# Mean square of the gated SSD output: the sum over the two inner blocks moves from elementwise adds into the matmul with ones

A Trainium2 kernel in raw Bass, reviewed for correctness before it was run.

## The reference

~~~python
import numpy as np
import jax
import jax.numpy as jnp
def _softmax(x, axis=-1):
    return jax.nn.softmax(x, axis=axis)
def _gelu(x):
    return jax.nn.gelu(x, approximate=True)
def _silu(x):
    return jax.nn.silu(x)
def _sigmoid(x):
    return jax.nn.sigmoid(x)
def _layernorm(x, axis=-1, eps=1e-05):
    m = jnp.mean(x, axis=axis, keepdims=True)
    v = jnp.var(x, axis=axis, keepdims=True)
    return (x - m) / jnp.sqrt(v + eps)
def _scatter_add(tgt, idx, src, axis=0):
    return tgt.at[idx].add(src)
def _segment_sum(src, seg, n):
    return jax.ops.segment_sum(src, seg, n)
kernel_name = 'mk_hybrid_d1_jaxref_r8_8fa387'
def setup_inputs(seed: int=0):
    np.random.seed(seed)
    _w = jnp.asarray
    def _L0_attn_a_setup():
        import jax, jax.numpy as jnp
        import numpy as np
        B, T, D, C = (8, 256, 128, 128)
        key = jax.random.key(seed)
        ks = jax.random.split(key, 16)
        s = 1.0 / np.sqrt(D)
        so = 1.0 / np.sqrt(C)
        return {'x': jax.random.normal(ks[0], (B, T, D), jnp.float32), 'Wq': jax.random.normal(ks[1], (D, C), jnp.float32) * s, 'bq': jax.random.normal(ks[2], (C,), jnp.float32) * 0.01, 'Wk': jax.random.normal(ks[3], (D, C), jnp.float32) * s, 'bk': jax.random.normal(ks[4], (C,), jnp.float32) * 0.01, 'Wv': jax.random.normal(ks[5], (D, C), jnp.float32) * s, 'bv': jax.random.normal(ks[6], (C,), jnp.float32) * 0.01, 'Wa': jax.random.normal(ks[7], (D, 1), jnp.float32) * s, 'ba': jax.random.normal(ks[8], (1,), jnp.float32) * 0.01, 'Wb': jax.random.normal(ks[9], (D, 1), jnp.float32) * s, 'bb': jax.random.normal(ks[10], (1,), jnp.float32) * 0.01, 'Wg': jax.random.normal(ks[11], (D, C), jnp.float32) * s, 'bg': jax.random.normal(ks[12], (C,), jnp.float32) * 0.01, 'Wo': jax.random.normal(ks[13], (C, D), jnp.float32) * so, 'bo': jax.random.normal(ks[14], (D,), jnp.float32) * 0.01}
    _L0_attn_a_in = _L0_attn_a_setup()
    def _L0_attn_b_setup():
        import jax, jax.numpy as jnp
        import numpy as np
        D_MODEL = 128
        D_STATE = 128
        D_CONV = 4
        HEADDIM = 64
        EXPAND = 2
        NGROUPS = 1
        CHUNK = 32
        D_INNER = EXPAND * D_MODEL
        NHEADS = D_INNER // HEADDIM
        CONV_DIM = D_INNER + 2 * NGROUPS * D_STATE
        D_IN_PROJ = 2 * D_INNER + 2 * NGROUPS * D_STATE + NHEADS
        EPS = 1e-05
        def _causal_dwconv(x, w, b):
            xp = jnp.pad(x, ((0, 0), (D_CONV - 1, 0), (0, 0))).transpose(0, 2, 1)
            y = jax.lax.conv_general_dilated(xp, w[:, None, :], window_strides=(1,), padding='VALID', dimension_numbers=('NCH', 'OIH', 'NCH'), feature_group_count=w.shape[0])
            return y.transpose(0, 2, 1) + b
        def _ssd(x, dt, A, Bm, Cm):
            b, l, h, p = x.shape
            g, n = (Bm.shape[2], Bm.shape[3])
            nc = l // CHUNK
            xc = x.reshape(b, nc, CHUNK, h, p)
            dtc = dt.reshape(b, nc, CHUNK, h)
            Bc = jnp.repeat(Bm.reshape(b, nc, CHUNK, g, n), h // g, axis=3)
            Cc = jnp.repeat(Cm.reshape(b, nc, CHUNK, g, n), h // g, axis=3)
            dA = dtc * A
            dA_cs = jnp.cumsum(dA, axis=2)
            xt = xc * dtc[..., None]
            diff = dA_cs[:, :, :, None, :] - dA_cs[:, :, None, :, :]
            causal = jnp.tril(jnp.ones((CHUNK, CHUNK), bool))[None, None, :, :, None]
            Lmat = jnp.where(causal, jnp.exp(diff), 0.0)
            scores = jnp.einsum('bcihn,bcjhn->bcijh', Cc, Bc) * Lmat
            y_diag = jnp.einsum('bcijh,bcjhp->bcihp', scores, xt)
            decay_states = jnp.exp(dA_cs[:, :, -1:, :] - dA_cs)
            states = jnp.einsum('bcjhn,bcjh,bcjhp->bchpn', Bc, decay_states, xt)
            chunk_decay = jnp.exp(dA_cs[:, :, -1, :])
            def step(s_prev, inp):
                cd, st = inp
                return (cd[:, :, None, None] * s_prev + st, s_prev)
            init = jnp.zeros((b, h, p, n), x.dtype)
            _, prev_states = jax.lax.scan(step, init, (jnp.moveaxis(chunk_decay, 1, 0), jnp.moveaxis(states, 1, 0)))
            prev_states = jnp.moveaxis(prev_states, 0, 1)
            y_off = jnp.einsum('bcihn,bcih,bchpn->bcihp', Cc, jnp.exp(dA_cs), prev_states)
            return (y_diag + y_off).reshape(b, l, h, p)
        key = jax.random.key(seed)
        ks = jax.random.split(key, 9)
        B, L = (1, 512)
        hidden_states = jax.random.normal(ks[0], (B, L, D_MODEL), jnp.float32)
        W_in = jax.random.normal(ks[1], (D_MODEL, D_IN_PROJ), jnp.float32) * D_MODEL ** (-0.5)
        conv_w = jax.random.normal(ks[2], (CONV_DIM, D_CONV), jnp.float32) * D_CONV ** (-0.5)
        conv_b = jnp.zeros((CONV_DIM,), jnp.float32)
        dt = jnp.exp(jax.random.uniform(ks[3], (NHEADS,), jnp.float32) * (np.log(0.1) - np.log(0.001)) + np.log(0.001))
        dt_bias = dt + jnp.log(-jnp.expm1(-dt))
        A_log = jnp.log(jax.random.uniform(ks[4], (NHEADS,), jnp.float32) * 15.0 + 1.0)
        D = jax.random.normal(ks[5], (NHEADS,), jnp.float32)
        norm_w = jnp.ones((D_INNER,), jnp.float32)
        W_out = jax.random.normal(ks[6], (D_INNER, D_MODEL), jnp.float32) * D_INNER ** (-0.5)
        return {'hidden_states': hidden_states, 'W_in': W_in, 'conv_w': conv_w, 'conv_b': conv_b, 'dt_bias': dt_bias, 'A_log': A_log, 'D': D, 'norm_w': norm_w, 'W_out': W_out}
    _L0_attn_b_in = _L0_attn_b_setup()
    def _L0_ffn_setup():
        import jax, jax.numpy as jnp
        import numpy as np
        DIM = 128
        HIDDEN = 384
        SCALE = 1.0 / 127.0
        def _dequant(w_int, dtype):
            return w_int.astype(dtype) * jnp.asarray(SCALE, dtype)
        key = jax.random.key(seed)
        k_x, k_g, k_u, k_d = jax.random.split(key, 4)
        x = jax.random.normal(k_x, (4, 256, DIM), dtype=jnp.float32)
        w_gate = jax.random.randint(k_g, (HIDDEN, DIM), -127, 128, dtype=jnp.int32)
        w_up = jax.random.randint(k_u, (HIDDEN, DIM), -127, 128, dtype=jnp.int32)
        w_down = jax.random.randint(k_d, (DIM, HIDDEN), -127, 128, dtype=jnp.int32)
        return {'x': x, 'w_gate': w_gate, 'w_up': w_up, 'w_down': w_down}
    _L0_ffn_in = _L0_ffn_setup()
    _d = {'L0_attn_a_x': _L0_attn_a_in['x'], 'L0_attn_a_Wq': _L0_attn_a_in['Wq'], 'L0_attn_a_bq': _L0_attn_a_in['bq'], 'L0_attn_a_Wk': _L0_attn_a_in['Wk'], 'L0_attn_a_bk': _L0_attn_a_in['bk'], 'L0_attn_a_Wv': _L0_attn_a_in['Wv'], 'L0_attn_a_bv': _L0_attn_a_in['bv'], 'L0_attn_a_Wa': _L0_attn_a_in['Wa'], 'L0_attn_a_ba': _L0_attn_a_in['ba'], 'L0_attn_a_Wb': _L0_attn_a_in['Wb'], 'L0_attn_a_bb': _L0_attn_a_in['bb'], 'L0_attn_a_Wg': _L0_attn_a_in['Wg'], 'L0_attn_a_bg': _L0_attn_a_in['bg'], 'L0_attn_a_Wo': _L0_attn_a_in['Wo'], 'L0_attn_a_bo': _L0_attn_a_in['bo'], 'L0_attn_b_W_in': _L0_attn_b_in['W_in'], 'L0_attn_b_conv_w': _L0_attn_b_in['conv_w'], 'L0_attn_b_conv_b': _L0_attn_b_in['conv_b'], 'L0_attn_b_dt_bias': _L0_attn_b_in['dt_bias'], 'L0_attn_b_A_log': _L0_attn_b_in['A_log'], 'L0_attn_b_D': _L0_attn_b_in['D'], 'L0_attn_b_norm_w': _L0_attn_b_in['norm_w'], 'L0_attn_b_W_out': _L0_attn_b_in['W_out'], 'L0_ffn_w_gate': _L0_ffn_in['w_gate'], 'L0_ffn_w_up': _L0_ffn_in['w_up'], 'L0_ffn_w_down': _L0_ffn_in['w_down']}
    _x0 = _d['L0_attn_a_x']
    _d['L0_attn_a_x'] = jax.random.normal(jax.random.fold_in(jax.random.key(seed), 1), (32, 256, 128), dtype=_x0.dtype)
    del _x0
    return _d
def reference(L0_attn_a_x, L0_attn_a_Wq, L0_attn_a_bq, L0_attn_a_Wk, L0_attn_a_bk, L0_attn_a_Wv, L0_attn_a_bv, L0_attn_a_Wa, L0_attn_a_ba, L0_attn_a_Wb, L0_attn_a_bb, L0_attn_a_Wg, L0_attn_a_bg, L0_attn_a_Wo, L0_attn_a_bo, L0_attn_b_W_in, L0_attn_b_conv_w, L0_attn_b_conv_b, L0_attn_b_dt_bias, L0_attn_b_A_log, L0_attn_b_D, L0_attn_b_norm_w, L0_attn_b_W_out, L0_ffn_w_gate, L0_ffn_w_up, L0_ffn_w_down):
    def _L0_attn_a_ref(x, Wq, bq, Wk, bk, Wv, bv, Wa, ba, Wb, bb, Wg, bg, Wo, bo):
        import jax, jax.numpy as jnp
        import numpy as np
        B, T, D, C = (8, 256, 128, 128)
        Bn = x.shape[0]
        Cn = Wq.shape[1]
        q = x @ Wq + bq
        k = x @ Wk + bk
        v = x @ Wv + bv
        k = k / jnp.maximum(jnp.linalg.norm(k, axis=-1, keepdims=True), 1e-12)
        alpha = jax.nn.sigmoid(x @ Wa + ba)
        beta = jax.nn.sigmoid(x @ Wb + bb)
        gate = jax.nn.sigmoid(x @ Wg + bg)
        I = jnp.eye(Cn, dtype=x.dtype)
        def step(S, ins):
            q_t, k_t, v_t, a_t, b_t, g_t = ins
            kkT = k_t[:, :, None] * k_t[:, None, :]
            trans = a_t[:, :, None] * (I - b_t[:, :, None] * kkT)
            vkT = v_t[:, :, None] * k_t[:, None, :]
            S = jnp.einsum('bij,bjk->bik', S, trans) + b_t[:, :, None] * vkT
            o = jnp.einsum('bc,bcd->bd', q_t, S) * g_t
            return (S, o)
        tfirst = lambda a: jnp.swapaxes(a, 0, 1)
        S0 = jnp.zeros((Bn, Cn, Cn), x.dtype)
        _, o = jax.lax.scan(step, S0, (tfirst(q), tfirst(k), tfirst(v), tfirst(alpha), tfirst(beta), tfirst(gate)))
        y = jnp.swapaxes(o, 0, 1) @ Wo + bo
        return y
    def _L0_attn_b_ref(hidden_states, W_in, conv_w, conv_b, dt_bias, A_log, D, norm_w, W_out):
        import jax, jax.numpy as jnp
        import numpy as np
        D_MODEL = 128
        D_STATE = 128
        D_CONV = 4
        HEADDIM = 64
        EXPAND = 2
        NGROUPS = 1
        CHUNK = 32
        D_INNER = EXPAND * D_MODEL
        NHEADS = D_INNER // HEADDIM
        CONV_DIM = D_INNER + 2 * NGROUPS * D_STATE
        D_IN_PROJ = 2 * D_INNER + 2 * NGROUPS * D_STATE + NHEADS
        EPS = 1e-05
        def _causal_dwconv(x, w, b):
            xp = jnp.pad(x, ((0, 0), (D_CONV - 1, 0), (0, 0))).transpose(0, 2, 1)
            y = jax.lax.conv_general_dilated(xp, w[:, None, :], window_strides=(1,), padding='VALID', dimension_numbers=('NCH', 'OIH', 'NCH'), feature_group_count=w.shape[0])
            return y.transpose(0, 2, 1) + b
        def _ssd(x, dt, A, Bm, Cm):
            b, l, h, p = x.shape
            g, n = (Bm.shape[2], Bm.shape[3])
            nc = l // CHUNK
            xc = x.reshape(b, nc, CHUNK, h, p)
            dtc = dt.reshape(b, nc, CHUNK, h)
            Bc = jnp.repeat(Bm.reshape(b, nc, CHUNK, g, n), h // g, axis=3)
            Cc = jnp.repeat(Cm.reshape(b, nc, CHUNK, g, n), h // g, axis=3)
            dA = dtc * A
            dA_cs = jnp.cumsum(dA, axis=2)
            xt = xc * dtc[..., None]
            diff = dA_cs[:, :, :, None, :] - dA_cs[:, :, None, :, :]
            causal = jnp.tril(jnp.ones((CHUNK, CHUNK), bool))[None, None, :, :, None]
            Lmat = jnp.where(causal, jnp.exp(diff), 0.0)
            scores = jnp.einsum('bcihn,bcjhn->bcijh', Cc, Bc) * Lmat
            y_diag = jnp.einsum('bcijh,bcjhp->bcihp', scores, xt)
            decay_states = jnp.exp(dA_cs[:, :, -1:, :] - dA_cs)
            states = jnp.einsum('bcjhn,bcjh,bcjhp->bchpn', Bc, decay_states, xt)
            chunk_decay = jnp.exp(dA_cs[:, :, -1, :])
            def step(s_prev, inp):
                cd, st = inp
                return (cd[:, :, None, None] * s_prev + st, s_prev)
            init = jnp.zeros((b, h, p, n), x.dtype)
            _, prev_states = jax.lax.scan(step, init, (jnp.moveaxis(chunk_decay, 1, 0), jnp.moveaxis(states, 1, 0)))
            prev_states = jnp.moveaxis(prev_states, 0, 1)
            y_off = jnp.einsum('bcihn,bcih,bchpn->bcihp', Cc, jnp.exp(dA_cs), prev_states)
            return (y_diag + y_off).reshape(b, l, h, p)
        b, l, _ = hidden_states.shape
        zxbcdt = hidden_states @ W_in
        z = zxbcdt[..., :D_INNER]
        xBC = zxbcdt[..., D_INNER:D_INNER + CONV_DIM]
        dt = zxbcdt[..., D_INNER + CONV_DIM:]
        xBC = jax.nn.silu(_causal_dwconv(xBC, conv_w, conv_b))
        x = xBC[..., :D_INNER].reshape(b, l, NHEADS, HEADDIM)
        Bm = xBC[..., D_INNER:D_INNER + NGROUPS * D_STATE].reshape(b, l, NGROUPS, D_STATE)
        Cm = xBC[..., D_INNER + NGROUPS * D_STATE:].reshape(b, l, NGROUPS, D_STATE)
        dt = jax.nn.softplus(dt + dt_bias)
        A = -jnp.exp(A_log)
        y = _ssd(x, dt, A, Bm, Cm) + x * D[None, None, :, None]
        y = y.reshape(b, l, D_INNER)
        y = y * jax.nn.silu(z)
        y = y * jax.lax.rsqrt(jnp.mean(y * y, axis=-1, keepdims=True) + EPS) * norm_w
        return y @ W_out
    def _L0_ffn_ref(x, w_gate, w_up, w_down):
        import jax, jax.numpy as jnp
        import numpy as np
        DIM = 128
        HIDDEN = 384
        SCALE = 1.0 / 127.0
        def _dequant(w_int, dtype):
            return w_int.astype(dtype) * jnp.asarray(SCALE, dtype)
        wg = _dequant(w_gate, x.dtype)
        wu = _dequant(w_up, x.dtype)
        wd = _dequant(w_down, x.dtype)
        gate = jnp.einsum('bsd,hd->bsh', x, wg)
        up = jnp.einsum('bsd,hd->bsh', x, wu)
        h = jax.nn.silu(gate) * up
        return jnp.einsum('bsh,dh->bsd', h, wd)
    x = L0_attn_a_x
    x = x + _L0_attn_a_ref(_layernorm(x, axis=-1), L0_attn_a_Wq, L0_attn_a_bq, L0_attn_a_Wk, L0_attn_a_bk, L0_attn_a_Wv, L0_attn_a_bv, L0_attn_a_Wa, L0_attn_a_ba, L0_attn_a_Wb, L0_attn_a_bb, L0_attn_a_Wg, L0_attn_a_bg, L0_attn_a_Wo, L0_attn_a_bo)
    x = x + _L0_ffn_ref(_layernorm(x, axis=-1), L0_ffn_w_gate, L0_ffn_w_up, L0_ffn_w_down)
    x = x + _L0_attn_b_ref(_layernorm(x, axis=-1), L0_attn_b_W_in, L0_attn_b_conv_w, L0_attn_b_conv_b, L0_attn_b_dt_bias, L0_attn_b_A_log, L0_attn_b_D, L0_attn_b_norm_w, L0_attn_b_W_out)
    x = x + _L0_ffn_ref(_layernorm(x, axis=-1), L0_ffn_w_gate, L0_ffn_w_up, L0_ffn_w_down)
    return x
_drawn_inputs = setup_inputs
def setup_inputs(seed=0):
    import zlib
    import numpy as np
    out = dict(_drawn_inputs(seed))
    spreads = {'L0_attn_b_conv_b': (0.0, 2.0), 'L0_attn_b_norm_w': (1.0, 0.6)}
    factors = {'L0_attn_a_bq': 8.0,
     'L0_attn_a_bk': 8.0,
     'L0_attn_a_bv': 8.0,
     'L0_attn_a_bg': 28.298,
     'L0_attn_a_bo': 3.485,
     'L0_attn_b_W_in': 8.0,
     'L0_attn_b_conv_w': 8.0,
     'L0_attn_b_dt_bias': 8.0,
     'L0_attn_b_A_log': 24.981,
     'L0_attn_b_D': 64.0,
     'L0_attn_b_W_out': 8.0}
    for name, (base, spread) in spreads.items():
        noise = np.random.default_rng([zlib.crc32(name.encode()), seed]).standard_normal(out[name].shape)
        drawn = base * np.exp(spread * noise) if base else spread * noise
        out[name] = jnp.asarray(drawn.astype(out[name].dtype))
    for name, factor in factors.items():
        out[name] = (out[name] * factor).astype(out[name].dtype)
    return out
~~~

## The kernel before

This version passed the check below.

Parts that the change does not touch are left out, as marked.

~~~python
import concourse.bass as bass
from concourse import mybir
from contextlib import ExitStack
BATCH, SEQ, DIM = 32, 256, 128
HIDDEN = 384
HEADS, HEAD_DIM, STATE = 4, 64, 128
INNER = HEADS * HEAD_DIM
TAPS = 4
CHUNK = 32
PROJ = 2 * INNER + 2 * STATE + HEADS
P = 128
TILES = BATCH * SEQ // P
GROUP_TILES = 4
GROUP = GROUP_TILES * P
STREAMS = 2
PAIRS = TILES // (GROUP_TILES * STREAMS)
PAIR_COLS = STREAMS * GROUP
BATCHES = GROUP // SEQ
SLAB = BATCHES * HEADS * P
TRI = SEQ + P
LEAF = 16
LEAVES = P // LEAF
ROW_PAD = P + 1
SETS = 4
LEVELS = (4, 5)
LAG_INV, LAG_END = 2, 3
KAB = P + 2
XNT_SETS = 8
QUAD = 4
LN_LEAD, DT_LEAD = 7, 6
PAIRS_AHEAD = 3
PIECES = 3
STRIPS = 2
DATA_ROWS = QUAD * STRIPS * PIECES
TINY = 2.0 ** -12
SPLIT = 1.5 * 2.0 ** 15
FLOOR = -128.0
NEVER = -30000.0
FF_BLOCKS = HIDDEN // P
SPLIT_BLOCKS = 2
ACT_TILES = 2
CONV_BLOCKS = (INNER + 2 * STATE) // P
INNER_BLOCKS = INNER // P
PHASES = 4
LN_EPS = 1e-5
RMS_EPS = 1e-5
DEQUANT = 1.0 / 127.0
NARROW = 128.0
def constants():
# ... lines 50 to 66 left out
    def words(one, count):
        return np.ascontiguousarray(np.tile(one.astype(np.float16), (1, count))).view(np.float32)
# ... lines 69 to 73 left out
def build(nc, x_in, Wq, bq, Wk, bk, Wv, bv, Wa, ba, Wb, bb, Wg, bg, Wo, bo,
# ... lines 75 to 77 left out
    ALU, ACT, AX = mybir.AluOpType, mybir.ActivationFunctionType, mybir.AxisListType
    ds = bass.ds
    ctx = ExitStack()
    with ctx:
        def sb(name, shape, dt=f32):
            return ctx.enter_context(nc.sbuf_tensor(name, shape, dt))
        def sem(name):
            return ctx.enter_context(nc.semaphore(name))
# ... lines 86 to 92 left out
        TAB = (4 + len(LEVELS)) * P + LEAF * LEAF
# ... lines 94 to 101 left out
        eps_cols = sb("eps_cols", [P, STREAMS * GROUP_TILES])
        ones_col = sb("ones_col", [P, 1])
        wq_sb, wg_sb, wo_sb = sb("wq_sb", [P, P]), sb("wg_sb", [P, P]), sb("wo_sb", [P, P])
        wkab_sb, wv_sb = sb("wkab_sb", [P, KAB]), sb("wv_sb", [P, P])
# ... lines 106 to 130 left out
        U = range(STREAMS)
# ... lines 132 to 146 left out
        ARENA = 20 * GROUP + 64
# ... lines 148 to 172 left out
        LT_dram = [nc.dram_tensor(f"LT_dram{u}", [GROUP_TILES, ROW_PAD, P], f32).ap() for u in U]
        R_dram = [nc.dram_tensor(f"R_dram{u}", [GROUP_TILES, ROW_PAD, P], f32).ap() for u in U]
# ... lines 175 to 181 left out
        yT = [carve(GROUP) for _ in range(INNER_BLOCKS)]
        ysq = [carve(GROUP) for _ in range(INNER_BLOCKS)]
        ms, rms = carve(GROUP_TILES), carve(GROUP_TILES)
        DT = GROUP_TILES * HEADS
        QCOLS = QUAD * DT
        QROWS = QUAD * BATCHES * HEADS
# ... lines 188 to 198 left out
        pieces_dram = [nc.dram_tensor(f"pieces_dram{k}", [PIECES, QROWS, SEQ], f16).ap() for k in range(2)]
        bank = [[ctx.enter_context(nc.psum_tensor(f"bank{u}_{k}", [P, GROUP], f32)) for k in range(4)]
                for u in U]
        inv_bank, begin_bank, end_bank = bank[0][0:2], [bank[0][2], bank[0][3], bank[1][0]], bank[1][1:4]
        k_and_ab = [begin_bank[0][:, t * KAB:(t + 1) * KAB] for t in range(GROUP_TILES - 1)] + [begin_bank[1][:, 0:KAB]]
        conv_bank, mid_bank, step_bank, y_bank = bank[0][0:2], bank[0][2:4], bank[1][0:2], bank[1][2:4]
        group0_in, group1_in, second_x_in, third_x_in, rest_x_in, x_out = (
            sem(n) for n in ("group0_in", "group1_in", "second_x_in", "third_x_in", "rest_x_in", "x_out"))
# ... lines 207 to 231 left out
        conv_mm, z_mm, xtok_mm, cb_mm, hy_mm, E_mm, dt_mm, conv_init, tap_done, xbc_done, sz_done, xt_done, cb_done = (
            pace(n) for n in ("conv_mm", "z_mm", "xtok_mm", "cb_mm", "hy_mm", "E_mm", "dt_mm", "conv_init", "tap_done",
                              "xbc_done", "sz_done", "xt_done", "cb_done"))
        hgam_done, score_done, ydt_done, yT_done, ysq_done, ysum_done, z_done = (
            pace(n) for n in ("hgam_done", "score_done", "ydt_done", "yT_done", "ysq_done", "ysum_done", "z_done"))
        chain_step, diff_step, split_step, e_done, dAT_mm, rows_set, pieces_out = (
            sem(n) for n in ("chain_step", "diff_step", "split_step", "e_done", "dAT_mm", "rows_set", "pieces_out"))
# ... lines 239 to 244 left out
        K_DMAS, ATTN_DMAS = 6, 8
        LATER_DMAS = 8 + CONV_BLOCKS + INNER_BLOCKS + HEADS
# ... lines 247 to 259 left out
        GROUPS = PAIRS * STREAMS
        TILE_LEAF = LEAF * P + LEAF
        LEAF_STEPS = 2 * (LEAF - 2) + 1
# ... lines 263 to 312 left out
        SSD_HALVES = GROUPS + 2
# ... lines 314 to 334 left out
        SERIES = [1.0 / n for n in range(13, 2, -2)]
        TAPS_ALL = (TAPS - 1) * CONV_BLOCKS
        DT_AT, DA_AT, CSUM_AT, SUM_AT, CHAIN, DIFFS, SPLITS = 15, 16, 17, 19, 19, 6, 6
# ... lines 338 to 469 left out
        def _(pool):
            nc.gpsimd.memset(half_neg[:, :], -0.5).then_inc(consts_set, 1)
            nc.gpsimd.memset(eps_cols[:, :], LN_EPS).then_inc(consts_set, 1)
            nc.gpsimd.memset(ones_col[:, :], 1.0).then_inc(consts_set, 1)
            pool.wait_ge(consts_set, 3)
            def ln_rstd_of(n, k):
                u = k % STREAMS
                pool.wait_ge(mv_done, done(n))
                nc.gpsimd.tensor_tensor(var_eps[u][:, :], mv[u][:, :, 1], eps_cols[:, 0:GROUP_TILES], ALU.add).then_inc(var_done, 1)
                pool.wait_ge(var_done, done(n))
                pool.wait_ge(xn_done, done(n - 2))
                nc.gpsimd.tensor_tensor(rstd[u][:, :], var_eps[u][:, :], half_neg[:, 0:GROUP_TILES], ALU.pow).then_inc(rstd_done, 1)
            def leaf_steps(n, k, first, last):
                V = leaf_grid(leafV[k % 2][:, :])
# ... lines 484 to 500 left out
            def attention_half(b, s, i, e, nxt):
# ... lines 502 to 508 left out
                if e is not None:
# ... lines 510 to 512 left out
                    nc.gpsimd.tensor_tensor(tile4(xb[k % 2]), tile4(x_all[:, at_cols(n)]),
                                            bo_row[:, :].unsqueeze(1).broadcast_to([P, GROUP_TILES, P]),
                                            ALU.add).then_inc(xb_done, 1)
                if nxt is not None:
                    ln_rstd_of(*nxt)
# ... lines 518 to 536 left out
            def pair_ln(run, p):
                n = pair_n(run, p)
                pool.wait_ge(mv_done, done(n + 1))
                nc.gpsimd.tensor_tensor(pair_var[:, :], pair_mv[p % 2][:, :, 1], eps_cols[:, :], ALU.add).then_inc(var_done, STREAMS)
                pool.wait_ge(var_done, done(n + 1))
                pool.wait_ge(xn_done, done(n - 3))
                nc.gpsimd.tensor_tensor(pair_rstd[p % 2][:, :], pair_var[:, :], half_neg[:, :], ALU.pow).then_inc(rstd_done, STREAMS)
            def normalise_rest(run, p, u):
# ... lines 545 to 547 left out
                for t in range(ACT_TILES, GROUP_TILES):
                    at = u * GROUP_TILES + t
                    last = nc.gpsimd.tensor_scalar(xn[u][:, cols(t)], tile_at(p, u, t), pair_rstd[p % 2][:, at:at + 1],
                                                   pair_shift[p % 2][:, at:at + 1], ALU.mult, ALU.add)
                last.then_inc(xn_rest[u], 1)
            def ffn(run, first_rest=lambda: None):
# ... lines 554 to 576 left out
            def diffs(q):
                def turn(n, ins):
                    ins.then_inc(diff_step, 1)
                    if n < DIFFS:
                        pool.wait_ge(diff_step, DIFFS * q + n)
                of_chunk = csum.rearrange("r (c t) -> r c t", t=CHUNK)
                step_of_chunk = dstep.rearrange("r (c t) -> r c t", t=CHUNK)
                pool.wait_ge(chain_step, CHAIN * q + CSUM_AT)
                turn(1, nc.gpsimd.tensor_tensor(step_of_chunk[:, :, 1:CHUNK], of_chunk[:, :, 1:CHUNK],
                                                of_chunk[:, :, 0:CHUNK - 1], ALU.subtract))
                turn(2, nc.gpsimd.tensor_copy(step_of_chunk[:, :, 0:1], of_chunk[:, :, 0:1]))
                turn(3, nc.gpsimd.tensor_scalar(coarse0, dstep, FLOOR, SPLIT, ALU.max, ALU.add))
                turn(4, nc.gpsimd.tensor_scalar(coarse, coarse0, SPLIT, None, ALU.subtract))
                turn(5, nc.gpsimd.tensor_scalar(clamped, dstep, FLOOR, None, ALU.max))
                turn(6, nc.gpsimd.tensor_tensor(fine, clamped, coarse, ALU.subtract))
            def split_sums(q):
                def turn(n, ins):
                    ins.then_inc(split_step, 1)
                    if n < SPLITS:
                        pool.wait_ge(split_step, SPLITS * q + n)
                pool.wait_ge(pieces_out, 16 * q)
                pool.wait_ge(chain_step, CHAIN * q + SUM_AT)
                turn(1, nc.gpsimd.tensor_copy(pieces[:, 0, :], Dhi))
                turn(2, nc.gpsimd.tensor_tensor(rest, Dhi, pieces[:, 0, :], ALU.subtract))
                turn(3, nc.gpsimd.tensor_tensor(rest, rest, Dlo, ALU.add))
                turn(4, nc.gpsimd.tensor_copy(pieces[:, 1, :], rest))
                turn(5, nc.gpsimd.tensor_tensor(rest, rest, pieces[:, 1, :], ALU.subtract))
                turn(6, nc.gpsimd.tensor_scalar(pieces[:, 2, :], rest, 1.0 / TINY, None, ALU.mult))
            def space_half(b, e, f, x, turn, d, diff_q, split_q):
                if f is not None:
                    gated_y(f, 1)
                if x is not None:
                    ln_rstd_of(*x)
                if f is not None:
                    pool.wait_ge(ysq_done, done(INNER_BLOCKS * f + 1))
                    nc.gpsimd.tensor_tensor(ysq[0][f % 2], ysq[0][f % 2], ysq[1][f % 2], ALU.add).then_inc(ysum_done, 1)
                if e is not None:
                    score_of(e, 0)
                if f is not None:
                    pool.wait_ge(ms_done, done(f))
                    pool.wait_ge(x_done, past(2 * GROUPS + f - 2))
                    nc.gpsimd.tensor_tensor(rms[f % 2], ms[f % 2], half_neg[:, 0:GROUP_TILES], ALU.pow).then_inc(rms_done, 1)
                if e is not None:
                    score_of(e, 1)
                    score_of(e, 2)
                    score_of(e, 3)
                if diff_q is not None:
                    diffs(diff_q)
                if split_q is not None:
                    split_sums(split_q)
                if e is not None and e < GROUPS - 1:
                    gated_y(e, 0)
            def root_of_last():
                pool.wait_ge(ms_done, done(GROUPS - 1))
                pool.wait_ge(x_done, past(3 * GROUPS - 3))
                nc.gpsimd.tensor_tensor(rms[(GROUPS - 1) % 2], ms[(GROUPS - 1) % 2], half_neg[:, 0:GROUP_TILES],
                                        ALU.pow).then_inc(rms_done, 1)
            for p in range(1, 1 + PAIRS_AHEAD):
                for u in U:
                    normalise_rest(0, PAIRS + p, u)
                if p < PAIRS_AHEAD:
                    pair_ln(0, PAIRS + p + 1)
            diffs(0)
            for h in range(1, SSD_HALVES - 1):
                space_half(*ssd_half(h), quad_at(h, 2), quad_at(h, 3))
            ffn(1, root_of_last)
        @block.scalar
        def _(act):
# ... lines 645 to 797 left out
            def square_y(f, r):
                act.wait_ge(yT_done, done(INNER_BLOCKS * f + r))
                act.wait_ge(ms_mm, past(f - 2))
                nc.scalar.activation(ysq[r][f % 2], yT[r][f % 2], ACT.Square).then_inc(ysq_done, 1)
            def decay_of(e, h, batch):
                act.wait_ge(E_mm, done(decay_at(e, h, batch)))
# ... lines 804 to 882 left out
        def _(dve):
# ... lines 884 to 926 left out
            def attention_half(b, s, i, e, nxt):
                if nxt is not None:
                    stats_at(*nxt)
                if b is not None:
                    n, k = b
                    dve.wait_ge(k_mm, done(n))
                    for part, dst, bias in ((slice(P, KAB), ablog, bab_row), (slice(0, P), kb, bk_row)):
                        three = begin_bank[0][:, 0:3 * KAB].rearrange("p (t c) -> p t c", c=KAB)[:, :, part]
                        nc.vector.tensor_tensor(tile4(dst[k % 2])[:, 3, :], k_and_ab[3][:, part], bias[:, :], ALU.add)
                        last = nc.vector.tensor_tensor(tile4(dst[k % 2])[:, 0:3, :], three,
                                                       bias[:, :].unsqueeze(1).broadcast_to([P, 3, part.stop - part.start]),
                                                       ALU.add)
                        last.then_inc(ablog_done if dst is ablog else kb_done, 1)
                if nxt is not None:
# ... lines 941 to 946 left out
                if b is not None:
                    n, k = b
                    dve.wait_ge(ksq_done, done(n))
                    nc.vector.tensor_reduce(kss[k % 2], tile4(ksq[k % 2]), AX.X, ALU.add).then_inc(kss_done, 1)
                    dve.wait_ge(kss_done, done(n))
                    nc.vector.tensor_scalar(kss[k % 2], kss[k % 2], 1e-24, None, ALU.max).then_inc(kmax_done, 1)
                if i is not None:
# ... lines 954 to 956 left out
                    nc.vector.tensor_tensor(tile4(vtok[k % 2]), tile4(begin_bank[2][:, :]), per_tile(bv_row[:, :]),
                                            ALU.add).then_inc(v_done, 1)
                if e is not None:
                    n, k = e
# ... lines 961 to 968 left out
                if b is not None:
# ... lines 970 to 976 left out
                    for batch in range(BATCHES):
                        for c in range(2):
                            last = nc.vector.tensor_tensor_scan(
                                gam[k][:, strip(batch, c)], begin_bank[1][:, batch * SEQ + c * P:(batch + 1) * SEQ],
                                eye_zero[:, 0:SEQ - c * P], 0.0, ALU.mult, ALU.add)
                    last.then_inc(gam_done, 1)
                if e is not None:
# ... lines 984 to 1004 left out
                if s is not None:
# ... lines 1006 to 1008 left out
                    nc.vector.scalar_tensor_tensor(leaf_grid(leafR[k % 2][:, :]), V, -1.0, eye2,
                                                   ALU.mult, ALU.add).then_inc(leaf_done, 1)
                if i is not None:
                    n, k = i
# ... lines 1013 to 1017 left out
                if e is not None:
# ... lines 1019 to 1021 left out
                    nc.vector.tensor_tensor(x_all[:, at_cols(n)], end_bank[0][:, :], xb[k % 2],
                                            ALU.add).then_inc(x_done, 1)
            def ahead(h):
                if h == 1:
# ... lines 1026 to 1045 left out
            ahead(GROUPS + LAG_END - 1)
            def attention_end(part):
                n = GROUPS - 1
                k = n % SETS
                if part == 0:
                    dve.wait_ge(corr_mm, done(n))
                    second = tile4(vtok[k % 2])[:, 1:GROUP_TILES:2, :]
                    nc.vector.tensor_tensor(second, second,
                                            end_bank[1][:, 0:BATCHES * P].rearrange("p (b c) -> p b c", c=P),
                                            ALU.subtract).then_inc(v1_done, 1)
                elif part == 1:
                    dve.wait_ge(PT_mm, done(n))
                    dve.wait_ge(OT_mm, done(n - 2))
                    gated(PT_strip, PT[k % 2], k, end_bank).then_inc(PT_done, 1)
                elif part == 2:
                    dve.wait_ge(OT_mm, done(n))
                    dve.wait_ge(g_done, done(n))
                    dve.wait_ge(y_mm, done(n - 2))
                    nc.vector.tensor_tensor(og[k % 2], end_bank[2][:, :], gT[k % 2], ALU.mult).then_inc(og_done, 1)
                elif part == 4:
                    dve.wait_ge(y_mm, done(n))
                    dve.wait_ge(xb_done, done(n))
                    nc.vector.tensor_tensor(x_all[:, at_cols(n)], end_bank[0][:, :], xb[k % 2],
                                            ALU.add).then_inc(x_done, 1)
                    weights_ready()
            def pair_stats(run, p, u):
# ... lines 1072 to 1085 left out
            def ffn(run, last_group, at_end):
# ... lines 1087 to 1091 left out
                def add_residual(u, i):
                    dve.wait_ge(down_mm, upto(i + PAIRS * run + 1, u))
                    nc.vector.scalar_tensor_tensor(x_all[:, group_cols(i, u)], bank[u][3][:, :], DEQUANT,
                                                   x_all[:, group_cols(i, u)], ALU.mult, ALU.add).then_inc(x_done, 1)
                def ffn_half(u, i, prev):
                    n = FF_BLOCKS * (i + PAIRS * run)
# ... lines 1098 to 1109 left out
                    if u == 0:
                        pair_shifts(run, i + 1)
                        low_x(i, 1)
                    elif i + 1 < PAIRS:
                        low_x(i + 1, 0)
                    if first:
# ... lines 1116 to 1154 left out
            def add_residual(e):
                dve.wait_ge(out_mm, done(e))
                dve.wait_ge(rms_done, done(e))
                for t in range(GROUP_TILES):
                    xs = x_all[:, e * GROUP + t * P:e * GROUP + (t + 1) * P]
                    last = nc.vector.scalar_tensor_tensor(xs, y_bank[0][:, cols(t)], rms[e % 2][:, t:t + 1], xs,
                                                          ALU.mult, ALU.add)
                last.then_inc(x_done, 1)
            def with_bias(d, groups=1):
# ... lines 1164 to 1166 left out
                nc.vector.tensor_tensor(
                    biased.rearrange("p (t h) -> p t h", h=HEADS), psum.rearrange("p (t h) -> p t h", h=HEADS),
                    dtb_row[:, :].unsqueeze(1).broadcast_to([P, groups * GROUP_TILES, HEADS]), ALU.add).then_inc(z_done, groups)
            def chained(q, at, ins):
                ins.then_inc(chain_step, 1)
# ... lines 1172 to 1179 left out
            def softplus_middle(q):
                at = 2
                dve.wait_ge(e_done, q + 1)
                at = chained(q, at, nc.vector.tensor_scalar(den_dt[:, :], e_dt[:, :], 2.0, None, ALU.add))
                prior(q, at)
                at = chained(q, at, nc.vector.reciprocal(rec_dt[:, :], den_dt[:, :]))
# ... lines 1186 to 1191 left out
            def softplus_series(q, first, last):
                at = 7 + first
                for c in SERIES[first:last]:
                    prior(q, at)
                    at = chained(q, at, nc.vector.scalar_tensor_tensor(acc_dt[:, :], acc_dt[:, :], c, w2_dt[:, :],
                                                                       ALU.add, ALU.mult))
            def softplus_end(q):
                at = 13
                prior(q, at)
                at = chained(q, at, nc.vector.scalar_tensor_tensor(acc_dt[:, :], acc_dt[:, :], 1.0, w_dt[:, :], ALU.add, ALU.mult))
                prior(q, at)
                at = chained(q, at, nc.vector.scalar_tensor_tensor(dt_dt[q % 2][:, :], acc_dt[:, :], 2.0, relu_dt[:, :],
                                                                   ALU.mult, ALU.add))
                assert at == DT_AT
                prior(q, at)
# ... lines 1207 to 1211 left out
            def chunk_sums(q):
# ... lines 1213 to 1215 left out
                for c in range(2):
                    last = nc.vector.tensor_tensor_scan(csum[:, cols(c)], keep[0:QROWS, :], mid_bank[1][0:QROWS, cols(c)], 0.0,
                                                        ALU.mult, ALU.add)
                last.then_inc(chain_step, 1)
            def running_sums(q):
                every = ones_col[0:QROWS, :].broadcast_to([QROWS, SEQ])
                dve.wait_ge(diff_step, DIFFS * (q + 1))
                if q > 0:
                    dve.wait_ge(split_step, SPLITS * q)
                at = CSUM_AT
                at = chained(q, at, nc.vector.tensor_tensor_scan(Dhi, every, coarse, 0.0, ALU.mult, ALU.add))
                at = chained(q, at, nc.vector.tensor_tensor_scan(Dlo, every, fine, 0.0, ALU.mult, ALU.add))
                assert at == SUM_AT
            def split_first():
# ... lines 1230 to 1235 left out
                turn(2, nc.vector.tensor_tensor(rest, Dhi, pieces[:, 0, :], ALU.subtract))
                turn(3, nc.vector.tensor_tensor(rest, rest, Dlo, ALU.add))
                turn(4, nc.vector.tensor_copy(pieces[:, 1, :], rest))
                turn(5, nc.vector.tensor_tensor(rest, rest, pieces[:, 1, :], ALU.subtract))
                turn(6, nc.vector.tensor_scalar(pieces[:, 2, :], rest, 1.0 / TINY, None, ALU.mult))
            def taps(b, r):
                src_of = conv_bank[r % 2][:, :].rearrange("p (b t) -> p b t", t=SEQ)
                acc_of = xbc[r][b % 2].rearrange("p (b t) -> p b t", t=SEQ)
                for s in range(1, TAPS):
# ... lines 1245 to 1248 left out
                    nc.vector.scalar_tensor_tensor(acc_of[:, :, s:SEQ], src_of[:, :, 0:SEQ - s], convw_sb[:, r, TAPS - 1 - s:TAPS - s],
                                                   acc_of[:, :, s:SEQ], ALU.mult, ALU.add).then_inc(tap_done, 1)
            def skip(e, r):
                dve.wait_ge(hy_mm, done(INNER_BLOCKS * e + r))
                dve.wait_ge(out_mm, past(e - 2))
                nc.vector.scalar_tensor_tensor(yT[r][e % 2], xbc[r][e % 2], skip_col[:, r:r + 1], y_bank[r][:, :],
                                               ALU.mult, ALU.add).then_inc(ydt_done, 1)
            def times_dt(b, r):
                dve.wait_ge(xtok_mm, done(token_at(b, r)))
                dve.wait_ge(hy_mm, past(INNER_BLOCKS * (b - 2) + r))
                dve.wait_ge(chain_step, CHAIN * (b // QUAD) + DT_AT)
                by_head = "p (t h c) -> p t h c"
                dt = dt_dt[b // QUAD % 2][:, quad_cols(b)].rearrange("p (t h) -> p t h", h=HEADS)[:, :, 2 * r:2 * r + 2]
                nc.vector.tensor_tensor(
                    xt[b % 2].rearrange(by_head, t=GROUP_TILES, h=HEADS)[:, :, 2 * r:2 * r + 2, :],
                    mid_bank[r][:, :].rearrange(by_head, t=GROUP_TILES, h=2),
                    dt.unsqueeze(3).broadcast_to([P, GROUP_TILES, 2, HEAD_DIM]), ALU.mult).then_inc(xt_done, 1)
            def mean_square(f):
                dve.wait_ge(ms_mm, done(f))
                dve.wait_ge(rms_done, past(f - 2))
                nc.vector.tensor_scalar(ms[f % 2], y_bank[1][:, 0:GROUP_TILES], 1.0 / INNER, RMS_EPS,
                                        ALU.mult, ALU.add).then_inc(ms_done, 1)
            def gated_last(r):
                g = GROUPS - 1
                dve.wait_ge(ydt_done, done(INNER_BLOCKS * g + r))
                dve.wait_ge(sz_done, done(turned_pair(g, r)))
                dve.wait_ge(yT_done, done(INNER_BLOCKS * g - 1 + r))
                nc.vector.tensor_tensor(yT[r][g % 2], yT[r][g % 2], siluz[r][g % 2], ALU.mult).then_inc(yT_done, 1)
            def last_group(part):
                g = GROUPS - 1
                if part == 0:
                    add_residual(g - 1)
                elif part == 1:
                    skip(g, 0)
                    gated_last(0)
                elif part == 2:
                    skip(g, 1)
                    gated_last(1)
                elif part == 3:
                    dve.wait_ge(ysq_done, done(INNER_BLOCKS * g + 1))
                    nc.vector.tensor_tensor(ysq[0][g % 2], ysq[0][g % 2], ysq[1][g % 2], ALU.add).then_inc(ysum_done, 1)
                elif part == 4:
                    mean_square(g)
                else:
                    add_residual(g)
            def space_half(b, e, f, x, turn, d, quads):
                begin_q, chunk_q, sums_q = quads
                if x is not None:
                    stats_at(*x)
                if d is not None:
                    with_bias(d)
                if b is not None:
                    taps(b, 0)
                if chunk_q is not None:
                    softplus_series(chunk_q, 3, 6)
                    softplus_end(chunk_q)
                if x is not None:
                    shift_at(*x)
                if b is not None:
                    taps(b, 1)
                if chunk_q is not None:
                    chunk_sums(chunk_q)
                if e is not None:
                    times_dt(e, 0)
                if f is not None:
                    mean_square(f)
                if sums_q is not None:
                    running_sums(sums_q)
                if b is not None:
                    taps(b, 2)
                if f is not None and b is not None:
# ... lines 1320 to 1357 left out
        def _(pe):
# ... lines 1359 to 1528 left out
            in_order(attention_half, ahead, GROUPS + LAG_END - 1)
            def attention_end(part):
                n = GROUPS - 1
                k = n % SETS
                if part is None:
                    pe.wait_ge(R6_done, done(n))
                    pe.wait_ge(v_done, done(n))
# ... lines 1536 to 1548 left out
                    for t in range(BATCHES):
                        nc.tensor.transpose(end_bank[2][:, cols(2 * t)], w0tok[k % 2][:, cols(t)], ident)
                elif part == 0:
                    pe.wait_ge(v1_done, done(n))
                    for t in range(1, GROUP_TILES, 2):
                        last = mm(end_bank[2][:, cols(t)], vtok[k % 2][:, cols(t)], Rm[k % 2][:, cols(t)], start=True, stop=True)
                    last.then_inc(WT_mm, 1)
                    pe.wait_ge(ffT_done, 6)
                elif part == 1:
                    pe.wait_ge(WT_done, done(n))
                    pe.wait_ge(q_done, done(n))
# ... lines 1560 to 1563 left out
                    last.then_inc(PT_mm, 1)
                elif part == 2:
                    pe.wait_ge(PT_done, done(n))
                    for t in range(BATCHES):
# ... lines 1568 to 1587 left out
            def ffn_of(run, exact16, last_group):
                phase = 2 * run + 1
                def gate_up(u, i, j):
# ... lines 1591 to 1597 left out
                    if j == 0:
                        pe.wait_ge(xl_done[u], x_parts(run, i, u))
                        pe.wait_ge(silu_done[u], nth(n))
                        pe.wait_ge(hid_done[u], nth(n))
                    elif j == 1:
                        pe.wait_ge(x_done, upto(it, u))
                    else:
# ... lines 1605 to 1679 left out
                to = step_bank[batch]
                at = batch * HEADS + h
                pe.wait_ge(hgam_done, past(decay_at(e, h, batch) - BATCHES))
                mm(to[:, 0:TRI], from_slab[side][j][:, at * P:(at + 1) * P], to_rows[side][:, at * TRI:(at + 1) * TRI],
                   start=True, stop=False)
                mm(to[:, 0:TRI].rearrange("p (s c) -> p s c", c=P)[:, 0:3:2, :], ident16[:, :],
                   never16[:, :].rearrange("p (s c) -> p s c", c=P), start=False, stop=True).then_inc(E_mm, 1)
            def head_outputs(e, r):
                pe.wait_ge(score_done, done(HEADS * e + 2 * r + 1))
                x_of = tile4(xt[e % 2])
                for batch in range(BATCHES):
                    for c in range(2):
                        for k in range(2):
                            h = 2 * r + k
                            last = mm(y_bank[r][k * HEAD_DIM:(k + 1) * HEAD_DIM, batch * SEQ + c * P:(batch + 1) * SEQ],
                                      x_of[:, 2 * batch + c, h * HEAD_DIM:(h + 1) * HEAD_DIM], score[h][:, strip(batch, c)],
                                      start=(c == 0), stop=(c == 1))
                last.then_inc(hy_mm, 1)
            def token_major(g, r):
                pe.wait_ge(xbc_done, done(xbc_at(g, r)))
                for t in range(GROUP_TILES):
                    last = nc.tensor.transpose(mid_bank[r][:, cols(t)], xbc[r][g % 2][:, cols(t)], ident)
                last.then_inc(xtok_mm, 1)
            def products(e, batch):
                pe.wait_ge(xbc_done, done(xbc_at(e, 3)))
                for c in range(2):
                    last = mm(mid_bank[batch][:, c * SEQ:c * SEQ + SEQ - c * P], xbc[2][e % 2][:, cols(2 * batch + c)],
                              xbc[3][e % 2][:, batch * SEQ + c * P:(batch + 1) * SEQ], start=True, stop=True)
                last.then_inc(cb_mm, 1)
            def mean_squares(f):
                pe.wait_ge(ysum_done, done(f))
                pe.wait_ge(ydt_done, done(INNER_BLOCKS * f + 1))
                for t in range(GROUP_TILES):
                    last = mm(y_bank[1][:, t:t + 1], ysq[0][f % 2][:, cols(t)], ones_col[:, :], start=True, stop=True)
                last.then_inc(ms_mm, 1)
            def out_of(f):
                pe.wait_ge(yT_done, done(INNER_BLOCKS * f + 1))
                for t in range(GROUP_TILES):
                    for r in range(INNER_BLOCKS):
                        last = mm(y_bank[0][:, cols(t)], yT[r][f % 2][:, cols(t)], wout_sb[:, r, :],
                                  start=(r == 0), stop=(r == INNER_BLOCKS - 1))
                last.then_inc(out_mm, 1)
            def last_group(part):
                f = GROUPS - 1
                if part == 0:
                    pe.wait_ge(x_done, past(2 * GROUPS + f - 1))
                    pe.wait_ge(xt_done, done(token_at(f, 0)))
                    head_outputs(f, 0)
                elif part == 1:
                    pe.wait_ge(ms_done, past(f - 1))
                    head_outputs(f, 1)
                elif part == 2:
                    out_of(f)
                else:
                    mean_squares(f)
            def space_half(b, e, f, x, turn, d, rows_q):
                if e is not None:
                    pe.wait_ge(xt_done, past(token_at(e - 1, 0)))
                    gate(e, 0)
                if b is not None:
                    pe.wait_ge(xnT_done, done(2 * GROUPS + b))
                    conv(b, 0)
                if f is not None:
                    pe.wait_ge(x_done, past(2 * GROUPS + f - 1))
# ... lines 1744 to 1774 left out
                    if turn is not None:
                        pe.wait_ge(xnT_done, done(turn[0]))
                    pe.wait_ge(sz_done, done(turned_pair(e, 0)))
                    products(e, 0)
                    if e == 0:
                        quad_landed(e)
                        log_decay(e, 0, 1)
                        log_decay(e, 0, 0)
                        log_decay(e, 1, 1)
                        log_decay(e, 1, 0)
                    log_decay(e, 2, 1)
                if rows_q is not None:
                    pe.wait_ge(cb_done, done(turned_pair(e, 1)))
                    steps_to_rows(rows_q)
                    conv(b, 2)
                    pe.wait_ge(chain_step, CHAIN * rows_q + CSUM_AT)
                    gate(b, 1)
                elif b is not None:
                    if e is not None:
                        pe.wait_ge(cb_done, done(turned_pair(e, 1)))
                    else:
                        pe.wait_ge(z_done, done(d))
                    gate(b, 1)
                    conv(b, 2)
                if e is not None:
                    log_decay(e, 2, 0)
                    pe.wait_ge(cb_done, done(turned_pair(e, 0)))
                    token_major(e, 0)
                    log_decay(e, 3, 1)
                if f is not None:
                    pe.wait_ge(ysum_done, done(f))
                    pe.wait_ge(ydt_done, done(INNER_BLOCKS * f + 1))
                    for t in range(GROUP_TILES):
                        last = mm(y_bank[1][:, t:t + 1], ysq[0][f % 2][:, cols(t)], ones_col[:, :], start=True, stop=True)
                    last.then_inc(ms_mm, 1)
                if e is not None:
                    log_decay(e, 3, 0)
                if b is not None:
                    conv(b, 3)
                if f is not None:
                    pe.wait_ge(yT_done, done(INNER_BLOCKS * f + 1))
                    for t in range(GROUP_TILES):
                        for r in range(INNER_BLOCKS):
                            last = mm(y_bank[0][:, cols(t)], yT[r][f % 2][:, cols(t)], wout_sb[:, r, :],
                                      start=(r == 0), stop=(r == INNER_BLOCKS - 1))
                    last.then_inc(out_mm, 1)
            def turn_ahead(g):
                pe.wait_ge(xn_rest[g % STREAMS], nth(PAIRS + g // STREAMS))
                if g >= 2 * STREAMS:
                    pe.wait_ge(xnT_done, done(2 * GROUPS + g - STREAMS))
                transposes_of(2 * GROUPS + g, g, (mid_bank, step_bank)[g % 2][0])
            of_token(1)
            turn_ahead(2)
            turn_ahead(3)
            of_token(2)
            of_token(3)
            conv(0, 0)
            turn_ahead(4)
            turn_ahead(5)
            conv(0, 1)
            pe.wait_ge(z_done, done(QUAD - 1))
            steps_to_rows(0)
            turn_ahead(6)
            conv(0, 2)
# ... lines 1839 to 1853 left out
_INS = ['L0_attn_a_x', 'L0_attn_a_Wq', 'L0_attn_a_bq', 'L0_attn_a_Wk', 'L0_attn_a_bk', 'L0_attn_a_Wv', 'L0_attn_a_bv',
# ... lines 1855 to 1857 left out
def kernel(**inputs):
# ... lines 1859 to 1864 left out
    for name in _INS:
        a = _np.ascontiguousarray(inputs[name])
        arrays[f"in_{name}"] = a
        args.append(nc.dram_tensor(f"in_{name}", a.shape, _mybir.dt.from_np(a.dtype), kind="ExternalInput").ap())
    table = constants()
    arrays["in_tables"] = table
    args.append(nc.dram_tensor("in_tables", table.shape, _mybir.dt.float32, kind="ExternalInput").ap())
    out = nc.dram_tensor("out", (BATCH, SEQ, DIM), _mybir.dt.float32, kind="ExternalOutput").ap()
# ... lines 1873 to 1876 left out
~~~

## The change

The RMS norm in the state-space phase needs the sum of squares over 256 inner channels, held as two 128-partition blocks `ysq[0]` and `ysq[1]`. Earlier, an elementwise add (GpSimd in the steady loop, VectorE for the last group) merged the blocks before a matmul against `ones_col`. Now TensorE takes both blocks directly and accumulates them in PSUM with `start=(r == 0)` and `stop=(r == INNER_BLOCKS - 1)`. This removes a full-width add per group and one hop through `ysum_done`, so TensorE waits on `ysq_done` itself.

~~~diff
--- before.py
+++ after.py
@@ -606,11 +606,8 @@
                 if f is not None:
                     gated_y(f, 1)
                 if x is not None:
                     ln_rstd_of(*x)
-                if f is not None:
-                    pool.wait_ge(ysq_done, done(INNER_BLOCKS * f + 1))
-                    nc.gpsimd.tensor_tensor(ysq[0][f % 2], ysq[0][f % 2], ysq[1][f % 2], ALU.add).then_inc(ysum_done, 1)
                 if e is not None:
                     score_of(e, 0)
                 if f is not None:
                     pool.wait_ge(ms_done, done(f))
@@ -1283,11 +1280,8 @@
                     gated_last(0)
                 elif part == 2:
                     skip(g, 1)
                     gated_last(1)
-                elif part == 3:
-                    dve.wait_ge(ysq_done, done(INNER_BLOCKS * g + 1))
-                    nc.vector.tensor_tensor(ysq[0][g % 2], ysq[0][g % 2], ysq[1][g % 2], ALU.add).then_inc(ysum_done, 1)
                 elif part == 4:
                     mean_square(g)
                 else:
                     add_residual(g)
@@ -1706,12 +1700,14 @@
                     last = mm(mid_bank[batch][:, c * SEQ:c * SEQ + SEQ - c * P], xbc[2][e % 2][:, cols(2 * batch + c)],
                               xbc[3][e % 2][:, batch * SEQ + c * P:(batch + 1) * SEQ], start=True, stop=True)
                 last.then_inc(cb_mm, 1)
             def mean_squares(f):
-                pe.wait_ge(ysum_done, done(f))
+                pe.wait_ge(ysq_done, done(INNER_BLOCKS * f + 1))
                 pe.wait_ge(ydt_done, done(INNER_BLOCKS * f + 1))
                 for t in range(GROUP_TILES):
-                    last = mm(y_bank[1][:, t:t + 1], ysq[0][f % 2][:, cols(t)], ones_col[:, :], start=True, stop=True)
+                    for r in range(INNER_BLOCKS):
+                        last = mm(y_bank[1][:, t:t + 1], ysq[r][f % 2][:, cols(t)], ones_col[:, :],
+                                  start=(r == 0), stop=(r == INNER_BLOCKS - 1))
                 last.then_inc(ms_mm, 1)
             def out_of(f):
                 pe.wait_ge(yT_done, done(INNER_BLOCKS * f + 1))
                 for t in range(GROUP_TILES):
@@ -1801,12 +1797,14 @@
                     pe.wait_ge(cb_done, done(turned_pair(e, 0)))
                     token_major(e, 0)
                     log_decay(e, 3, 1)
                 if f is not None:
-                    pe.wait_ge(ysum_done, done(f))
+                    pe.wait_ge(ysq_done, done(INNER_BLOCKS * f + 1))
                     pe.wait_ge(ydt_done, done(INNER_BLOCKS * f + 1))
                     for t in range(GROUP_TILES):
-                        last = mm(y_bank[1][:, t:t + 1], ysq[0][f % 2][:, cols(t)], ones_col[:, :], start=True, stop=True)
+                        for r in range(INNER_BLOCKS):
+                            last = mm(y_bank[1][:, t:t + 1], ysq[r][f % 2][:, cols(t)], ones_col[:, :],
+                                      start=(r == 0), stop=(r == INNER_BLOCKS - 1))
                     last.then_inc(ms_mm, 1)
                 if e is not None:
                     log_decay(e, 3, 0)
                 if b is not None:
~~~

## The check

The check is the build for the chip, then a run in the instruction-level simulator with its race detector on. The run must end, and the outputs must be finite and agree with the reference within bounds. The ways it can end:

A. it passes
B. a data race: two accesses to the same memory (SBUF, PSUM or DRAM) that nothing orders, a PSUM bank conflict among them
C. a semaphore race: a wait that different increments can meet, or an increment or clear that is not ordered with a wait and can change what the wait sees
D. deadlock or hang: instructions wait on each other for ever, whether the build finds the cycle, the simulator stops, or the run times out
E. NaN or inf turns up in an output or on the way
F. wrong values: finite, but they differ from the reference by more than the check allows
G. a read of memory that was never written or still holds another tile's data, or an access out of bounds
H. the build refuses the kernel: no space, an operand or instruction that the hardware rules do not allow, or a check of the builder such as low-precision accumulation
I. the chip stops the program with an error

## The review, before the run

**PSUM accumulation.** Each column `y_bank[1][:, t:t + 1]` gets a start matmul and then a stop matmul, back to back. The next column's start clears the written-bits of the whole bank over those quadrants (Trainium skill, "PSUM — Partial Sum Buffer"). By then the previous column is complete, and its data stays. `out_of` already uses the same pattern on `y_bank[0]`. Safe.

**`ysq` write to read.** ScalarE writes both blocks and increments `ysq_done`. TensorE now waits `ysq_done, done(INNER_BLOCKS * f + 1)`, the same threshold GpSimd used before. ScalarE squares block 0 and then block 1 of each group, so that count covers both blocks of f. Safe.

**`ysq` reuse.** `square_y` waits `ms_mm, past(f - 2)`, and `ms_mm` rides on the last matmul, after all eight reads. Safe.

**`y_bank[1]` and `yT`.** The wait on `ydt_done` remains, so `skip(f, 1)` has read the bank before the columns overwrite it. `skip(e, r)` rewrites `yT` after `out_mm` of e-2. In the steady loop that `out_mm` still follows TensorE's wait on `ysq_done`, so the square's read is covered. Safe.

**GpSimd, steady loop.** It loses one wait and one add. `rms` is still gated by `ms_done`. `gated_y(f, 1)` still precedes `score_of(e, 0)`. Nothing visible there needs `ysum_done`.

**`ysum_done`.** It now has no producer. Both visible TensorE waits on it are replaced. A wait in the omitted lines would block, but none is visible.

**Arena overlap.** `ysq[1]` of the last group is now read by TensorE instead of VectorE while the second FFN starts. An overlaid FFN buffer could in principle lose its ordering. `ysq[0]` already had TensorE as its last reader, so this is a small residue.

**Numerics.** Only the association of an fp32 sum changes. Shapes are unchanged: K=128, M=128, N=1.

**VectorE `last_group`, the place that deserves the least trust.** The chain was parts 0, 1, 2, 3, 4 and `else`. The change deletes `elif part == 3:` outright and leaves:

`elif part == 4: mean_square(g)` / `else: add_residual(g)`

The call sites are in the `ffn` of VectorE, which the diff does not touch. In the version that passed, part 3 must have been called. The GpSimd loop runs `range(1, SSD_HALVES - 1)`, h = 1..16. With f trailing h by two, that gives f up to 14, which fits `root_of_last` handling group 15 separately. So only part 3 produced `ysum_done` for g = 15, and `mean_squares(15)` waited for it.

Part 3 must also have come before part 4. `mean_square(15)` waits `ms_mm`, which needed that sum; the reverse order would already have hung.

After the change, the same call with 3 is no longer a separate case. It falls into `else` and runs `add_residual(15)` ahead of `mean_square(15)`. Tracing it:

- VectorE waits `out_mm, done(15)`. TensorE reaches this through `out_of`, since `gated_last(0)` and `gated_last(1)` ran in parts 1 and 2.
- VectorE then waits `rms_done, done(15)`. GpSimd has produced the roots of groups 0..14 only. The sixteenth comes from `root_of_last`.
- `root_of_last` waits `ms_done, done(GROUPS - 1)`. Its only producer is `mean_square(15)` on VectorE, in part 4, behind the blocked wait.

The cycle is VectorE (`rms_done`) → GpSimd (`ms_done`) → VectorE part 4. TensorE can finish `mean_squares(15)`, but nobody takes the result. An empty `part == 3` branch would be needed. `attention_end` tolerates the same unused part because its chain ends in `elif part == 4` with no `else`.

Were it not blocked, the final part would add group 15's residual a second time; execution never gets that far. No earlier race shows up in groups 0..14, so the hang should be the first failure.

Chances: A 4%, B 3%, C 1%, D 89%, E 0.5%, F 1.5%, G 0.5%, H 0.5%, I 0%.

Forecast: D

## The result

The version deadlocked.

~~~text
DeadlockException: Deadlock detected!
simulate(): machine quiescent with 10 timeline(s) still parked — deadlock:
  core 0 I-12112: parked on SemWait { wait: SyncWait { sync_type: semaphore, id: 238, ant_name: Some("hid_done0"), wait_mode: sem_ge_imm, wait_value: Some(27), wait_reg: None }, receive_overhead_ns: 12 }
  core 0 I-2347: parked on SemWait { wait: SyncWait { sync_type: semaphore, id: 188, ant_name: Some("ms_done"), wait_mode: sem_ge_imm, wait_value: Some(16), wait_reg: None }, receive_overhead_ns: 8 }
  core 0 I-355: parked on SemWait { wait: SyncWait { sync_type: semaphore, id: 128, ant_name: Some("x_done"), wait_mode: sem_ge_imm, wait_value: Some(49), wait_reg: None }, receive_overhead_ns: 0 }
  core 0 I-4531: parked on SemWait { wait: SyncWait { sync_type: semaphore, id: 238, ant_name: Some("hid_done0"), wait_mode: sem_ge_imm, wait_value: Some(27), wait_reg: None }, receive_overhead_ns: 8 }
  core 0 I-4533: parked on DeviceAcquire { device: Engine { engine: Activation, component: WAIT_STAGE }, role: OTHER, parts: DeviceParts { mask: 65535, mode: 0 } }
  core 0 I-7708: parked on SemWait { wait: SyncWait { sync_type: semaphore, id: 189, ant_name: Some("rms_done"), wait_mode: sem_ge_imm, wait_value: Some(16), wait_reg: None }, receive_overhead_ns: 7 }
  core 0 I-7709: parked on DeviceAcquire { device: Engine { engine: DVE, component: WAIT_STAGE }, role: OTHER, parts: DeviceParts { mask: 65535, mode: 0 } }
  core 0 I-7710: parked on DeviceAcquire { device: Engine { engine: DVE, component: WAIT_STAGE }, role: OTHER, parts: DeviceParts { mask: 65535, mode: 0 } }
  core 0 I-7711: parked on DeviceAcquire { device: Engine { engine: DVE, component: WAIT_STAGE }, role: OTHER, parts: DeviceParts { mask: 65535, mode: 0 } }
  core 0 I-7714: parked on DeviceAcquire { device: Engine { engine: DVE, component: WAIT_STAGE }, role: OTHER, parts: DeviceParts { mask: 65535, mode: 0 } }
  Core 0: PL waits for DVE, DVE waits for PL.
  The program has branches, so an instruction said to be still to come may never run.
  Core 0: PL is stuck at I-2347 (EventSemaphore, just before kernel.py:629): ms_done (Sem188) is 15 and must be >= 16. DVE I-7718 (TensorScalarPtr, kernel.py:1266) would add 1, but comes 7 instructions after I-7708, where DVE is stuck.
  Core 0: DVE is stuck at I-7708 (TensorScalarPtr, kernel.py:1157): rms_done (Sem189) is 15 and must be >= 16. PL I-2348 (TensorTensor, kernel.py:629) would add 1, but comes 1 instruction after I-2347, where PL is stuck.
[cut]
~~~

## The repair

A later version passed the same check. Against the failing version:

~~~diff
--- before.py
+++ after.py
@@ -1277,19 +1277,19 @@
                     add_residual(g - 1)
                 elif part == 1:
                     skip(g, 0)
                     gated_last(0)
                 elif part == 2:
                     skip(g, 1)
                     gated_last(1)
                 elif part == 4:
                     mean_square(g)
-                else:
+                elif part == 5:
                     add_residual(g)
             def space_half(b, e, f, x, turn, d, quads):
                 begin_q, chunk_q, sums_q = quads
                 if x is not None:
                     stats_at(*x)
                 if d is not None:
                     with_bias(d)
                 if b is not None:
                     taps(b, 0)
~~~

## Why

The fault is in VectorE's `last_group`. The change deleted the whole `elif part == 3:` branch but kept the bare `else:` at the end of the chain. A call with 3 is no longer a separate case. It falls into `else` and runs `add_residual(g)`, with g = `GROUPS - 1` = 15.

`PAIRS` is 64 / (4 × 2) = 8 and `GROUPS` is 16. The GpSimd loop of `space_half` takes the square roots of groups 0 to 14, which is why `rms_done` stands at 15. The sixteenth root comes from `root_of_last`.

On VectorE the code order after the change is `add_residual(15)` and later `mean_square(15)`. The first waits with `dve.wait_ge(rms_done, done(e))`, which is 16. The second holds the increment of `ms_done`.

On GpSimd `root_of_last` first has `pool.wait_ge(ms_done, done(GROUPS - 1))`, also 16, and then the `ALU.pow` that increments `rms_done`.

So VectorE waits for GpSimd's root, and GpSimd waits for a mean square that stands behind VectorE's own wait. The tool reports both edges. PL is stuck at I-2347, where "ms_done (Sem188) is 15 and must be >= 16", and the instruction that would add 1 "comes 7 instructions after I-7708, where DVE is stuck". DVE is stuck at I-7708, where "rms_done (Sem189) is 15 and must be >= 16", and the missing increment "comes 1 instruction after I-2347, where PL is stuck". The wait on `out_mm` that precedes it in `add_residual` is not where VectorE stopped.

The call sites are not printed, but the evidence pins the argument. `part == 0` runs `add_residual(g - 1)`, which needs only 15 roots, so a wait for 16 means the `else` branch was taken before part 4. In the earlier version, any value that took `else` before part 4 would have met the same cycle, and that version passed. Only 3 had a branch of its own there and has none now.

The repair replaces `else:` with `elif part == 5:`. A call with 3 then matches nothing, part 4 runs `mean_square(15)`, GpSimd takes the root, and part 5 adds the residual. This cures the cause: the order of the work is right again and no wait was weakened. The repair touches no other line.

The lines on TensorE that accumulate `ysq[0]` and `ysq[1]` into `y_bank[1]`, and the waits moved from `ysum_done` to `ysq_done`, have nothing to do with the deadlock. They are unchanged in the version that passed. The removed GpSimd add is equally uninvolved.

Two other repairs would fit the same evidence, both not run: an empty branch for part 3, or removing the call with 3.

The evidence does not settle what each of the remaining parked waits belongs to, such as `hid_done0` at 27 and `x_done` at 49, since the report is cut. They are outside the cycle that the tool names. It also shows no line where the call with 5 is made; that it exists follows from the repaired version agreeing with the reference.

## On a chip

A chip would very likely hang too, because two in-order engines would each wait on a semaphore that only the other's later instruction raises. The Trainium skill, "Debugging Trainium Hangs", lists unsatisfiable semaphore waits among the causes of kernel hangs. No run on a chip is shown.

## The review in hindsight

The review was right. The deciding step was to go past the new matmul code and read what remained of the VectorE chain: "It falls into `else` and runs `add_residual(15)` ahead of `mean_square(15)`". It recovered the hidden call order from the fact that the earlier version passed, then counted 15 roots against a wait for 16. The tool shows exactly those values on `rms_done` and `ms_done`.

One sentence is too strong: "An empty `part == 3` branch would be needed." The repair did without one by naming the last part explicitly, so the empty branch was only one of several cures. The count of groups 0 to 14 rested on "f trailing h by two", which lies in lines left out above; the value 15 on `rms_done` bears it out.

## What to carry to other kernels

When a branch is deleted from a chain that dispatches on a step number, look at where the callers' old number now lands. A closing `else:` turns a retired step that is still called into an extra run of the last one, whereas a chain that ends in an explicit `elif` makes it a step that does nothing. Then check the waits of the work that moved earlier against the increments still behind it on the same engine: here one early wait for 16 stood in front of the instruction that fed it through another engine.
